# A change to a kernel

A Trainium2 kernel in Tile for eight cores. Each change is traced through the code before it is run; then its result is given, and at the end why.

## The inputs

From the reference program:

~~~python
kernel_name = 'mk_seq_preln_d1_jaxref_r8_f7ae14'
_drawn_inputs = setup_float32
def setup_float32(seed: int=0):
    np.random.seed(seed)
    _w = jnp.asarray
    def _L0_attn_setup():
        import jax, jax.numpy as jnp
        import numpy as np
        DIM = 128
        HEADS = 16
        NEG = 10000000000.0
        def split_heads(v, heads):
            b, s, d = v.shape
            hd = d // heads
            v = v.reshape(b, s, hd, heads)
            return jnp.transpose(v, (0, 3, 1, 2))
        def merge_heads(v):
            b, h, s, hd = v.shape
            v = jnp.transpose(v, (0, 2, 3, 1))
            return v.reshape(b, s, h * hd)
        key = jax.random.key(0)
        kx, kq, kk, kv, ko = jax.random.split(key, 5)
        x = jax.random.normal(kx, (2, 256, DIM), dtype=jnp.float32)
        qw = 0.05 * jax.random.normal(kq, (DIM, DIM), dtype=jnp.float32)
        kw = 0.05 * jax.random.normal(kk, (DIM, DIM), dtype=jnp.float32)
        vw = 0.05 * jax.random.normal(kv, (DIM, DIM), dtype=jnp.float32)
        ow = 0.05 * jax.random.normal(ko, (DIM, DIM), dtype=jnp.float32)
        return {'x': x, 'qw': qw, 'kw': kw, 'vw': vw, 'ow': ow}
    _L0_attn_in = _L0_attn_setup()
    def _L0_ffn_setup():
        import jax, jax.numpy as jnp
        import numpy as np
        D_MODEL, D_FF, N_EXPERTS, TOP_K = (128, 512, 8, 2)
        B, S = (2, 256)
        key = jax.random.key(0)
        ks = jax.random.split(key, 7)
        scale = 0.02
        return {'x': jax.random.normal(ks[0], (B, S, D_MODEL), dtype=jnp.float32), 'W1': jax.random.normal(ks[1], (N_EXPERTS, D_MODEL, D_FF), dtype=jnp.float32) * scale, 'b1': jnp.zeros((N_EXPERTS, D_FF), dtype=jnp.float32), 'W2': jax.random.normal(ks[2], (N_EXPERTS, D_FF, D_MODEL), dtype=jnp.float32) * scale, 'b2': jnp.zeros((N_EXPERTS, D_MODEL), dtype=jnp.float32), 'Wg': jax.random.normal(ks[3], (D_MODEL, N_EXPERTS), dtype=jnp.float32) * scale, 'bg': jnp.zeros((N_EXPERTS,), dtype=jnp.float32)}
    _L0_ffn_in = _L0_ffn_setup()
    _d = {'L0_attn_x': _L0_attn_in['x'], 'L0_attn_qw': _L0_attn_in['qw'], 'L0_attn_kw': _L0_attn_in['kw'], 'L0_attn_vw': _L0_attn_in['vw'], 'L0_attn_ow': _L0_attn_in['ow'], 'L0_ffn_W1': _L0_ffn_in['W1'], 'L0_ffn_b1': _L0_ffn_in['b1'], 'L0_ffn_W2': _L0_ffn_in['W2'], 'L0_ffn_b2': _L0_ffn_in['b2'], 'L0_ffn_Wg': _L0_ffn_in['Wg'], 'L0_ffn_bg': _L0_ffn_in['bg']}
    _x0 = _d['L0_attn_x']
    _d['L0_attn_x'] = jax.random.normal(jax.random.fold_in(jax.random.key(0), 1), (4, 512, 128), dtype=_x0.dtype)
    del _x0
    return _d
def setup_float32(seed=0):
    import zlib
    import numpy as np
    out = dict(_drawn_inputs(seed))
    spreads = {'L0_ffn_b1': (0.0, 0.461), 'L0_ffn_b2': (0.0, 0.1), 'L0_ffn_bg': (0.0, 0.1)}
    factors = {'L0_attn_qw': 8.0, 'L0_attn_kw': 8.0}
    for name, (base, spread) in spreads.items():
        noise = np.random.default_rng([zlib.crc32(name.encode()), seed]).standard_normal(out[name].shape)
        drawn = base * np.exp(spread * noise) if base else spread * noise
        out[name] = jnp.asarray(drawn.astype(out[name].dtype))
    for name, factor in factors.items():
        out[name] = (out[name] * factor).astype(out[name].dtype)
    return out
def setup_inputs():
    return {k: jnp.asarray(v).astype(jnp.bfloat16) for k, v in setup_float32(0).items()}
~~~

## The kernel

This version passes the check below.

~~~python
import contextlib
import numpy as np
import ml_dtypes
import concourse.bass as bass
from concourse import mybir
from concourse.libnrt import (
    PhysicalAddress,
    get_dma_mask_from_physical,
    logical_to_physical_core_id,
)
BF = mybir.dt.bfloat16
F32 = mybir.dt.float32
AF = mybir.ActivationFunctionType
OP = mybir.AluOpType
ET = mybir.EngineType
H, HD, E = 16, 8, 8
EPS = 1e-5
def bc(ap, dim, n):
    shape = list(ap.shape)
    shape[dim] = n
    return ap.broadcast_to(shape)
def input_shard_spec():
    return {"L0_attn_x": (("core_a", "core_b"), None, None)}
def _masks():
    m = np.zeros((2, 128, 64), dtype=np.float32)
    pk = np.arange(64)[:, None]
    pq = np.arange(64)[None, :]
    for own in range(2):
        for kp in range(2):
            keep = (2 * pk + kp) <= (2 * pq + own)
            m[own, kp * 64 : (kp + 1) * 64] = np.where(keep, 3.0e38, 0.0)
    return m
def _masks_1():
    m = np.zeros((2, 128, 3, 32), dtype=np.float32)
    row = np.arange(128)[:, None]
    pk, kp = row // 64 * 32 + row % 32, row // 32 % 2
    pq = np.arange(32)[None, :]
    for own in range(2):
        up = np.where(2 * pk + kp <= 2 * (32 + pq) + own, 3.0e38, 0.0)
        lo = np.where(2 * (row % 32) + kp <= 2 * pq + own, 3.0e38, 0.0)
        m[own, :, 0], m[own, :, 1], m[own, :, 2] = up, up, lo
    return np.concatenate([_masks(), m.reshape(2, 128, 96)], axis=2).astype(ml_dtypes.bfloat16)
def _masks_q():
    m = np.zeros((2, 128, 2, 2, 128), dtype=np.float32)
    pq = np.arange(128)[:, None]
    k = np.arange(128)[None, :]
    order = ((k % 64, k // 64), (k // 64 * 32 + k % 32, k // 32 % 2))
    for own in range(2):
        for j, (pk, kp) in enumerate(order):
            for b in range(2):
                keep = 2 * (64 * b + pk) + kp <= 2 * pq + own
                m[own, :, j, b] = np.where(keep, 3.0e38, -3.0e38)
    return m.astype(ml_dtypes.bfloat16)
LO, HI = 1.0e-30, 1.0e30
def _head_mask():
    s = 1.0 / np.sqrt(np.float32(128.0))
    r = np.arange(128)
    m = np.zeros((128, 4), dtype=np.float32)
    m[r, (r % 32) // 8] = s
    return m
def kernel(tc, ins, outs):
    nc = tc.nc
    x = ins["L0_attn_x"]
    out = outs[0]
    mask_d = nc.inline_tensor(_masks_1(), name="mask_c")
    maskq_d = nc.inline_tensor(_masks_q(), name="maskq_c")
    ident_d = nc.inline_tensor(np.eye(128, dtype=np.float32).astype(ml_dtypes.bfloat16), name="ident_c")
    cst = np.zeros((128, 24), dtype=np.float32)
    cst[:, 0:8] = -np.arange(8, dtype=np.float32) * 2.0 ** -21
    cst[:, 8:16] = np.where(np.arange(8) % 2 == 0, 1.0, 0.5)
    cst[:, 16:20] = _head_mask()
    cst[:, 21] = np.e
    cst[0:8, 20] = np.where(np.arange(8) % 2 == 0, 1.0, 2.0)
    cst_d = nc.inline_tensor(cst, name="const_c")
    zero_d = nc.inline_tensor(np.zeros((1, 4104), dtype=ml_dtypes.bfloat16), name="zero_c")
    with contextlib.ExitStack() as es:
        sb = es.enter_context(tc.sbuf_pool(name="sb", bufs=1))
        ps = es.enter_context(tc.psum_pool(name="ps", bufs=3))
        pm = es.enter_context(tc.psum_pool(name="pm", bufs=2))
        _body(tc, nc, ins, x, out, (mask_d, maskq_d), ident_d, cst_d, zero_d, es, sb, ps, pm)
def _body(tc, nc, ins, x, out, masks_d, ident_d, cst_d, zero_d, es, sb, ps, pm):
    es.enter_context(tc.manual_schedule(engines={ET.PE, ET.Activation, ET.DVE, ET.Pool, ET.SP}))
    mask_d, maskq_d = masks_d
    V_, S_, G_, T_, Y_ = nc.vector, nc.scalar, nc.gpsimd, nc.tensor, nc.sync
    turn = [0]
    def stile(shape, dt, name):
        turn[0] += 1
        return ps.tile(shape, dt, name=name, offset=4096 * ((turn[0] - 1) % 3), bufs=1)
    x_all = [sb.tile([128, 2, 128], BF, name=f"x_all{j}") for j in range(2)]
    xv = x[0].rearrange("(j p r) d -> j p r d", j=2, p=128, r=2)
    wk = sb.tile([128, 128], BF, name="wk")
    wq = sb.tile([128, 128], BF, name="wq")
    wv = sb.tile([128, 128], BF, name="wv")
    wo = sb.tile([128, 128], BF, name="wo")
    ident = sb.tile([128, 128], BF, name="ident")
    cg = sb.tile([128, 24], F32, name="cg")
    mask = sb.tile([128, 160], BF, name="mask")
    maskq = sb.tile([128, 2, 256], BF, name="maskq")
    x_own = sb.tile([128, 2, 128], BF, name="x_own")
    w1 = sb.tile([128, E, 512], BF, name="w1")
    w1b = sb.tile([128, E, 512], BF, name="w1b")
    wg = sb.tile([128, 8], BF, name="wg")
    wgb = sb.tile([128, 8], BF, name="wgb")
    w2 = sb.tile([128, E, 4, 128], BF, name="w2")
    b2 = sb.tile([128, E, 128], BF, name="b2")
    b2o = sb.tile([128, 128], BF, name="b2o")
    b2x = sb.tile([128, 4, 128], BF, name="b2x")
    w1v = ins["L0_ffn_W1"][:, :, :].rearrange("e d f -> d e f")
    hm = cg[:, 16:20]
    Y_.dma_start(out=x_all[0][:], in_=xv[0])
    S_.dma_start(out=x_all[1][:], in_=xv[1])
    G_.dma_start(out=ident[:], in_=ident_d[:])
    Y_.dma_start(out=wk[:], in_=ins["L0_attn_kw"][:, :])
    S_.dma_start(out=wq[:], in_=ins["L0_attn_qw"][:, :])
    G_.dma_start(out=cg[:], in_=cst_d[:])
    S_.preload_act_table_set("natural_log_exp_and_others")
    par = T_.partition_id() % 2
    Y_.dma_start(out=wv[:], in_=ins["L0_attn_vw"][:, :])
    G_.dma_start(out=wg[1:128, :], in_=ins["L0_ffn_Wg"][1:128, :])
    G_.dma_start(out=wg[0:1, :], in_=ins["L0_ffn_bg"][:].rearrange("(o e) -> o e", o=1))
    G_.memset(wgb[0:1, :], 0.0)
    G_.dma_start(out=wgb[1:128, :], in_=bc(ins["L0_ffn_Wg"][0:1, :], 0, 127))
    par_s = Y_.partition_id() % 2
    Y_.dma_start(out=mask[:], in_=mask_d[bass.ds(par_s, 1)].rearrange("o p q -> (o p) q"))
    xo = x[0].rearrange("(j p r) d -> r p j d", j=2, p=128, r=2)
    def big(hlf):
        e4 = slice(1 - hlf, 8, 2)
        Y_.dma_start(out=w1[1:128, e4, :], in_=w1v[1:128, e4, :])
        Y_.dma_start(out=w1b[1:128, e4, :], in_=bc(w1v[0:1, e4, :], 0, 127))
    def late_loads():
        Y_.dma_start(out=b2[0:1], in_=ins["L0_ffn_b2"][:, :].rearrange("(o e) d -> o e d", o=1))
        Y_.dma_start(out=w1[0:1, :, :], in_=ins["L0_ffn_b1"][:, :].rearrange("(o e) f -> o e f", o=1))
        Y_.dma_start(out=w1b[0:1, :, :], in_=zero_d[:, 0:4096].rearrange("o (e f) -> o e f", e=8))
        big(0)
        Y_.dma_start(out=b2p[0:8, :], in_=ins["L0_ffn_b2"][:, :])
        Y_.dma_start(out=x_own[:], in_=xo[bass.ds(par_s, 1)].rearrange("o p j d -> (o p) j d"))
        Y_.dma_start(out=wo[:], in_=ins["L0_attn_ow"][:, :])
        big(1)
        Y_.dma_start(out=w2[:], in_=ins["L0_ffn_W2"][:, :, :].rearrange("e (p f) d -> p e f d", f=4))
        Y_.dma_start(out=maskq[:], in_=maskq_d[bass.ds(par_s, 1)].rearrange("o q j b k -> (o q) j (b k)"))
    warm = sb.tile([128, 512], BF, name="warm")
    KT = sb.tile([128, 4, 128], BF, name="KT")
    combz = sb.tile([128, 128], BF, name="combz")
    combb = sb.tile([128, 128], BF, name="combb")
    b2p = sb.tile([128, 128], BF, name="b2p")
    x1b = sb.tile([128, 128], F32, name="x1b")
    V = sb.tile([128, 4, H, 9], BF, name="V")
    P0 = [sb.tile([128, 4, 256], BF, name=f"P0_{r}") for r in range(4)]
    P1 = [sb.tile([128, 2, 448], BF, name=f"P1_{r}") for r in range(8)]
    D1 = [sb.tile([128, 2, 320], BF, name=f"D1_{r}") for r in range(4)]
    KX = sb.tile([128, 2, 2, 128], BF, name="KX")
    VX = sb.tile([128, 4, 4, 18], BF, name="VX")
    G = sb.tile([128, 4, 2, 2, 128], BF, name="G")
    xn2 = [sb.tile([128, 128], BF, name=f"xn2_{j}") for j in range(2)]
    ones = sb.tile([128, 128], BF, name="ones")
    epsc = sb.tile([128, 1], F32, name="epsc")
    mh = sb.tile([128, 1], F32, name="mh")
    V_.memset(warm[:], 0.0)
    V_.memset(epsc[:], EPS)
    V_.memset(mh[:], -0.5)
    wps = stile([128, 2, 512], F32, "wps")
    def dummy(n, cols=512):
        for _ in range(n):
            T_.matmul(wps[:, 0, 0:cols], warm[:, 0:128], warm[:, 0:cols], start=True, stop=True)
    dummy(5)
    for t in P0:
        V_.memset(t[:, :, 0:64], 0.0)
    for t in P1:
        V_.memset(t[:, :, 0:32], 0.0)
    V_.memset(V[:, :, :, 8:9], 1.0)
    for j in range(2):
        V_.memset(xn2[j][:, 0:1], 1.0)
    V_.memset(b2[:], 0.0)
    V_.memset(ones[:], 1.0)
    V_.memset(b2p[:], 0.0)
    late_loads()
    xT = sb.tile([128, 4, 128], BF, name="xT")
    Qx = [sb.tile([128, 4, 128], BF, name=f"Qx{j}") for j in range(2)]
    wq_p = sb.tile([128, 128], BF, name="wqp")
    wk_p = sb.tile([128, 128], BF, name="wkp")
    wv_p = wv[:].rearrange("k (d h) -> k h d", h=H)
    mv = [sb.tile([128, 2, 2], F32, name=f"mv{j}") for j in range(2)]
    rs = [sb.tile([128, 2, 1], F32, name=f"rs{j}") for j in range(2)]
    xn = [sb.tile([128, 2, 128], BF, name=f"xn{j}") for j in range(2)]
    def stats(j):
        st = sb.tile([128, 2, 6], F32, name=f"st{j}")
        for r in range(2):
            V_.bn_stats(st[:, r, :], x_all[j][:, r, :])
        for r in range(2):
            V_.bn_aggr(mv[j][:, r, :], st[:, r, :])
        for r in (slice(0, 1), slice(1, 2)) if j == 0 else (slice(0, 2),):
            S_.activation(rs[j][:, r], mv[j][:, r, 1:2], AF.Ln, bias=epsc[:], scale=1.0)
        for r in (slice(0, 1), slice(1, 2)) if j == 0 else (slice(0, 2),):
            S_.activation(rs[j][:, r], rs[j][:, r], AF.Exp, scale=-0.5)
    def norm(j, r, eng=V_):
        eng.tensor_scalar(xn[j][:, r, :], x_all[j][:, r, :], mv[j][:, r, 0:1], rs[j][:, r, :], OP.subtract, OP.mult)
    def trans(j):
        pt_ = stile([128, 2048], BF, "pt")
        pt = pt_[:, 0:256].rearrange("p (r q) -> p r q", r=2)
        for r in range(2):
            T_.transpose(pt[:, r, :], xn[j][:, r, :], ident[:])
        return pt
    def xt_evac(pt):
        V_.tensor_copy(
            xT[:, 2:4, :].rearrange("d b (h r q) -> d r (b h) q", h=2, r=2),
            pt.rearrange("d r (c q) -> d r c q", c=4),
        )
    def kq_mm(j):
        if j == 0:
            pq = pm.tile([128, 512], F32, name="pq", tag="m")[:]
            pk = pm.tile([128, 512], F32, name="pk", tag="m")[:]
        else:
            pkq = pm.tile([128, 512], F32, name="pkq", tag="m")
            pk, pq = pkq[:, 0:256], pkq[:, 256:384]
        if j == 0:
            own = xT[:, 0:2, bass.ds(par * 64, 64)]
        else:
            own = xT[:, 2:4, :].rearrange("d b (h w) -> d (b h) w", h=2)[:, :, bass.ds(par * 32, 32)]
        T_.matmul(pq[:, 0:128], wq_p[:], own)
        T_.matmul(pk[:, 0:256], wk_p[:], xT[:, 2 * j : 2 * j + 2, :])
        return pk, pq
    def k_evac(eng, j, pk):
        eng(KT[:, 2 * j : 2 * j + 2, :], pk[:, 0:256].rearrange("p (b k) -> p b k", b=2))
    def q_evac(j, pq, i0, n):
        V_.tensor_tensor(
            Qx[j][:, i0 : i0 + n, :],
            bc(pq[:, 0:128].unsqueeze(1), 1, n),
            bc(hm[:, i0 : i0 + n].unsqueeze(2), 2, 128),
            OP.mult,
        )
    def v_mm(j):
        pv = pm.tile([128, 4, 128], F32, name="pv", tag="m")
        for b in range(2):
            T_.matmul(pv[:, b, :], xT[:, 2 * j + b, :], wv_p)
        if j:
            for b in range(2):
                T_.matmul(pv[:, 2 + b, :], xT[:].rearrange("d b k -> d (b k)")[:, 128 * b + 192 : 128 * b + 320], wv_p)
        return pv
    def v_evac(j, pv):
        V_.tensor_copy(
            V[:, 2 * j : 2 * j + 2, :, 0:8].rearrange("k b h d -> k (b h) d"),
            pv[:, 0:2, :].rearrange("k b (h d) -> k (b h) d", d=8),
        )
    def vx_evac(pv, n):
        k = slice(64 * n, 64 * n + 64)
        V_.tensor_copy(
            VX[k, :, :, 9 * n : 9 * n + 8],
            pv[k, 2 * n : 2 * n + 2, :].rearrange("k b (c n i d) -> k (b c) n i d", c=2, n=2, d=8)[:, :, n],
        )
    def kx():
        for g in range(4):
            k = slice(32 * g, 32 * g + 32)
            V_.tensor_copy(KX[k, g // 2, :, 64 * (g % 2) : 64 * (g % 2) + 64], KT[k, 2:4, 0:64])
    attn = [sb.tile([128, 128], BF, name=f"attn{j}") for j in range(2)]
    rounds = [(0, gp, ip) for ip in range(2) for gp in range(2)] + [(1, gp, i) for i in range(4) for gp in range(2)]
    O = [None, None]
    m1 = mask[:, 0:64].unsqueeze(1)
    mU = mask[:, 64:96].unsqueeze(1)
    mBP = mask[:, 96:160].rearrange("k (s q) -> k s q", s=2).unsqueeze(1)
    def S1(dst, g, i, j, blk, q0):
        T_.matmul(
            dst,
            KT[32 * g : 32 * g + 32, blk, :],
            Qx[j][32 * g : 32 * g + 32, i, q0:128],
            start=True,
            stop=True,
            skip_group_check=True,
        )
    def S_tiles(warmup):
        s = [stile([128, 2, 512], F32, "s") for _ in range(2)]
        for _ in range(warmup):
            T_.matmul(s[0][:, 0, :], warm[:, 0:128], warm[:], start=True, stop=True, skip_group_check=True)
        return s
    def S(r, s=None):
        j, _, ip = rounds[r]
        s = s or S_tiles(0)
        if j == 0:
            for i2 in range(2):
                for blk, c0, q0, n in ((0, 64, 0, 128), (1, 0, 64, 64)):
                    for g in range(4):
                        c = 192 * i2 + c0
                        S1(s[g // 2][:, g % 2, c : c + n], g, 2 * ip + i2, 0, blk, q0)
        else:
            for blk, c0, q0, n in ((2, 0, 32, 96), (0, 96, 0, 128), (1, 224, 0, 128), (3, 352, 96, 32)):
                for g in range(4):
                    S1(s[g // 2][:, g % 2, c0 : c0 + n], g, ip, 1, blk, q0)
            for c in range(2):
                for b in range(2):
                    T_.matmul(s[c][:, b, 384:416], KX[:, c, b, :], Qx[1][:, ip, 64 * b : 64 * b + 32],
                              start=True, stop=True, skip_group_check=True)
        return s
    def ex(r, s):
        j = rounds[r][0]
        if j == 0:
            S_.activation(
                P0[r][:].rearrange("k (g i) c -> k g i c", g=2)[:, :, :, 64:256],
                s[:, :, 0:384].rearrange("k g (i c) -> k g i c", i=2),
                AF.Exp,
            )
        else:
            S_.activation(P1[r - 4][:, :, 32:448], s[:, :, 0:416], AF.Exp)
    def mk(r):
        if r < 4:
            dv = P0[r][:, :, 64:192].rearrange("k h (s q) -> k h s q", s=2)
            V_.tensor_tensor(dv, dv, bc(bc(m1.unsqueeze(1), 1, 4), 2, 2), OP.min)
        else:
            t, d = P1[r - 4], D1[r % 4]
            V_.tensor_tensor(
                d[:, :, 96:288].rearrange("k n (s q) -> k n s q", s=2)[:, :, :, 0:32],
                t[:, :, 384:448].rearrange("k n (s q) -> k n s q", s=2),
                bc(mBP, 1, 2),
                OP.min,
            )
            V_.tensor_tensor(t[:, :, 32:64], t[:, :, 32:64], bc(mU, 1, 2), OP.min)
    O_bank = []
    def o_new():
        O_bank.append(pm.tile([128, 512], F32, name="O", tag="m"))
        return O_bank[-1][:, 0 : 9 * H].rearrange("q (h d) -> q h d", h=H)
    def keep_warm(n):
        for _ in range(n):
            T_.matmul(O_bank[-1][:, 144:512], warm[:, 0:128], warm[:, 144:512], start=True, stop=True,
                      skip_group_check=True)
    def PV(r):
        j, gp, ip = rounds[r]
        if O[j] is None:
            O[j] = o_new()
        if j == 0:
            todo = [((2 * gp + gg) * 4 + 2 * ip + i2, P0[r][:, gg * 2 + i2, :], ((0, 128), (1, 0)))
                    for gg in range(2) for i2 in range(2)]
        else:
            d = D1[r % 4]
            todo = []
            for gg in range(2):
                t = P1[r - 4][:, gg]
                for n, (blk, st) in enumerate(
                    ((0, t[:, 128:256]), (1, t[:, 256:384]), (3, d[:, gg, 0:128]), (2, t[:, 0:128]))
                ):
                    hh = (2 * gp + gg) * 4 + ip
                    T_.matmul(O[1][:, hh, :], st, V[:, blk, hh, :], start=(n == 0 and gg == 0), stop=False,
                              skip_group_check=True)
            for b in range(2):
                hh = 8 * gp + ip
                T_.matmul(O[1][:, hh : hh + 5 : 4, :], d[:, b, 192 - 64 * b : 320 - 64 * b], VX[:, 2 * b + gp, ip, :],
                          start=False, stop=(b == 1), skip_group_check=True)
        for hh, p, blks in todo:
            for n, (blk, c) in enumerate(blks):
                T_.matmul(O[j][:, hh, :], p[:, c : c + 128], V[:, blk, hh, :],
                          start=(n == 0), stop=(n == len(blks) - 1))
    rc = [sb.tile([128, H, 1], F32, name=f"rc{j}") for j in range(2)]
    def fin_a(j):
        V_.reciprocal(rc[j][:], O[j][:, :, 8:9])
    def fin_b(j):
        V_.tensor_tensor(
            attn[j][:].rearrange("q (d h) -> q h d", h=H), O[j][:, :, 0:8], bc(rc[j][:], 2, 8), OP.mult
        )
    x1 = [sb.tile([128, 128], F32, name=f"x1_{j}") for j in range(2)]
    xn2T = [sb.tile([128, 128], BF, name=f"xn2T{j}") for j in range(2)]
    comb = [sb.tile([128, 8], F32, name=f"comb{j}") for j in range(2)]
    atS = [sb.tile([128, 128], BF, name=f"atS{j}") for j in range(2)]
    mv2 = [sb.tile([128, 2], F32, name=f"mv2{j}") for j in range(2)]
    rs2 = [sb.tile([128, 1], F32, name=f"rs2{j}") for j in range(2)]
    def small(j, shape, dt, name):
        return pm.tile(shape, dt, name=name, tag="m")
    def mid_t(j, warmup=0):
        at = small(j, [128, 512], BF, "at")
        for n in range(warmup):
            T_.transpose(at[:, 128 + 128 * n : 256 + 128 * n], warm[:, 0:128], ident[:])
        T_.transpose(at[:, 0:128], attn[j][:], ident[:])
        return lambda: V_.tensor_copy(atS[j][:], at[:, 0:128])
    pos = [None, None]
    def mid_p(j):
        pos[j] = small(j, [128, 512], F32, "po")
        T_.matmul(pos[j][:, 0:128], atS[j][:], wo[:])
    st2 = [sb.tile([128, 6], F32, name=f"st2{j}") for j in range(2)]
    def mid_o1(j):
        V_.tensor_tensor(x1[j][:], pos[j][:, 0:128], x_own[:, j, :], OP.add)
        V_.bn_stats(st2[j][:], x1[j][:])
    def mid_o2(j):
        V_.bn_aggr(mv2[j][:], st2[j][:])
        V_.tensor_scalar(rs2[j][:], mv2[j][:, 1:2], EPS, None, OP.add)
        if not j:
            mid_r(j)
    def mid_o_gate():
        gate_wc(0)
        V_.tensor_tensor(x1[1][:], pos[1][:, 0:128], x_own[:, 1, :], OP.add)
        gate_wc(1)
        V_.bn_stats(st2[1][:], x1[1][:])
        gate_wc(2)
        V_.bn_aggr(mv2[1][:], st2[1][:])
        V_.tensor_scalar(rs2[1][:], mv2[1][:, 1:2], EPS, None, OP.add)
        gate_wc(3)
        gate_wc(4)
        gate_wc(5)
    def mid_o(j):
        mid_o1(j)
        mid_o2(j)
    def mid_r(j):
        G_.tensor_tensor(rs2[j][:], rs2[j][:], mh[:], OP.pow)
    def mid_n(j):
        V_.tensor_scalar(xn2[j][:, 1:128], x1[j][:, 1:128], mv2[j][:, 0:1], rs2[j][:], OP.subtract, OP.mult)
    xts = [None, None]
    def mid_xt(j, bank=None):
        if bank is None:
            xts[j] = small(j, [128, 128], BF, "xt")
        else:
            xts[j] = ps.tile([128, 128], BF, name="xtb", offset=2048 * bank, bufs=1)
        T_.transpose(xts[j][:], xn2[j][:], ident[:])
    def mid_xe(j):
        V_.tensor_copy(xn2T[j][:], xts[j][:])
    def mid_x(j):
        mid_xt(j)
        mid_xe(j)
    L = [sb.tile([128, 8], F32, name=f"L{j}") for j in range(2)]
    t8 = [sb.tile([128, 8], F32, name=f"t8{j}") for j in range(2)]
    gb = [sb.tile([128, 1], F32, name=f"gb{j}") for j in range(2)]
    th = [sb.tile([128, 8], F32, name=f"th{j}") for j in range(2)]
    gps = [None, None]
    def gate_mm(j, dst=None):
        gps[j] = small(j, [128, 40], F32, "gp") if dst is None else dst
        T_.matmul(gps[j][:, 0:8], xn2T[j][:], wg[:])
    def gate_l(j):
        V_.tensor_tensor(L[j][:], gps[j][:, 0:8], cg[:, 0:8], OP.add)
    def gate_a(j):
        V_.max(t8[j][:], L[j][:])
        G_.tensor_scalar(gb[j][:], t8[j][:, 0:1], t8[j][:, 1:2], -0.5, OP.add, OP.mult)
    def gate_t(j):
        S_.activation(th[j][:], L[j][:], AF.Tanh, bias=gb[j][:], scale=1.0)
    cT = sb.tile([128, 128], BF, name="cT")
    cZ = sb.tile([128, 128], BF, name="cZ")
    cmb = [sb.tile([128, 8], F32, name=f"cm{j}") for j in range(2)]
    def gate_c(j, doubled):
        c = cmb[j]
        G_.tensor_scalar(c[:], L[j][:], t8[j][:, 1:2], 0.5, OP.is_ge, OP.mult)
        if doubled:
            G_.tensor_tensor(c[:], c[:], cg[:, 8:16], OP.mult)
    def gate_u(j):
        u = sb.tile([128, 8], F32, name=f"cu{j}")
        G_.tensor_scalar(u[:], th[j][:], 1.0, None, OP.add)
        G_.tensor_tensor(comb[j][:], u[:], cmb[j][:], OP.mult)
        if j:
            G_.tensor_tensor(combb[:, 0:8], u[:], cmb[j][:], OP.mult)
    gs = sb.tile([128, 1], F32, name="gs")
    ge = sb.tile([128, 2], F32, name="ge")
    gw = sb.tile([128, 2], F32, name="gw")
    gab = sb.tile([128, 2, 8], F32, name="gab")
    def gate_w():
        V_.max(t8[0][:], L[0][:])
        V_.tensor_tensor(ge[:, 0:1], t8[0][:, 1:2], t8[0][:, 0:1], OP.subtract)
        G_.tensor_tensor(ge[:, 1:2], cg[:, 21:22], ge[:, 0:1], OP.pow)
    def gate_wc(step):
        if step == 0:
            V_.tensor_scalar(gs[:], ge[:, 1:2], 1.0, None, OP.add)
        elif step == 1:
            V_.reciprocal(gw[:, 0:1], gs[:])
        elif step == 2:
            V_.tensor_tensor(gw[:, 1:2], ge[:, 1:2], gw[:, 0:1], OP.mult)
        elif step < 5:
            n = step - 3
            V_.tensor_scalar(gab[:, n], L[0][:], t8[0][:, n : n + 1], gw[:, n : n + 1], OP.is_ge, OP.mult)
        else:
            V_.tensor_tensor(combz[:, 0:8], gab[:, 0], gab[:, 1], OP.max)
            V_.tensor_tensor(comb[0][:], gab[:, 0], gab[:, 1], OP.max)
    def gate_b(j, doubled):
        gate_c(j, doubled)
        gate_u(j)
    ok = [sb.tile([128, 2, H], BF, name=f"ok{j}") for j in range(2)]
    okc = sb.tile([128, 2 * H], BF, name="okc")
    cnt = sb.tile([1, 1], mybir.dt.int32, name="cnt")
    def ok_rows(j):
        r = rc[j][:].rearrange("q h o -> q (h o)")
        G_.tensor_scalar(ok[j][:, 0], r, 1.0 / HI, None, OP.is_gt)
        G_.tensor_scalar(ok[j][:, 1], r, 1.0 / LO, None, OP.is_lt)
        G_.tensor_tensor(okc[:, j * H : (j + 1) * H], ok[j][:, 0], ok[j][:, 1], OP.mult)
    def ok_count(dst):
        T_.matmul(dst, ones[:], okc[:], start=True, stop=True, skip_group_check=True)
    def ok_sum(dst):
        with nc.allow_low_precision(reason="a count of at most 4096"):
            V_.reduce_sum(out=cnt[:], in_=dst, axis=mybir.AxisListType.X)
    def load_ok(engines):
        return nc.values_load(
            cnt[0:1, 0:1], engines=engines, skip_runtime_bounds_check_because="it is only compared, never an address"
        )
    def attn_max(j):
        O[j] = o_new()
        nb = 2 + 2 * j
        for hh in range(H):
            g, i = hh // 4, hh % 4
            sq = stile([128, 2, 512], F32, "sq")[:, 0, 0 : nb * 128]
            T_.matmul(sq, Qx[j][32 * g : 32 * g + 32, i, :], KT[32 * g : 32 * g + 32, 0:nb, :])
            sm = sb.tile([128, 512], F32, name="sm", tag="sm", bufs=2)[:, 0 : nb * 128]
            n0 = 256 * j
            if j:
                V_.tensor_copy(sm[:, 0:n0], sq[:, 0:n0])
            V_.tensor_tensor(sm[:, n0 : n0 + 256], sq[:, n0 : n0 + 256], maskq[:, j], OP.min)
            mx = sb.tile([128, 1], F32, name="mx", tag="mx", bufs=2)
            V_.reduce_max(out=mx[:], in_=sm, axis=mybir.AxisListType.X)
            V_.tensor_scalar(mx[:], mx[:], -1.0, None, OP.mult)
            pr = sb.tile([128, 512], BF, name="pr", tag="pr", bufs=2)
            S_.activation(pr[:, 0 : nb * 128], sm, AF.Exp, bias=mx[:])
            pT = stile([128, 2048], BF, "pT")
            for b in range(nb):
                T_.transpose(pT[:, b * 128 : (b + 1) * 128], pr[:, b * 128 : (b + 1) * 128], ident[:])
            pS = sb.tile([128, 512], BF, name="pS", tag="pS", bufs=2)
            V_.tensor_copy(pS[:, 0 : nb * 128], pT[:, 0 : nb * 128])
            for b in range(nb):
                T_.matmul(O[j][:, hh, :], pS[:, b * 128 : (b + 1) * 128], V[:, b, hh, :],
                          start=(b == 0), stop=(b == nb - 1))
    res = [sb.tile([128, 128], BF, name=f"res{j}") for j in range(2)]
    def h_new():
        return stile([128, 2, 4, 128], F32, "h")
    def h1_mm(j, h, ei, e):
        for f in range(4):
            T_.matmul(h[:, ei, f, :], w1[:, e, f::4], xn2T[j][:])
    def h_mm(j, es_):
        h = h_new()
        for ei, e in enumerate(es_):
            h1_mm(j, h, ei, e)
        return h
    def gelu(h, k, n):
        a = sb.tile([128, n, 4, 128], BF, name="ag", tag=f"ag{n}", bufs=6)
        S_.activation(a[:], h[:, k : k + n], AF.Gelu)
        return a
    def silu_t(h):
        a = sb.tile([128, 2, 4, 128], BF, name="at", tag="at", bufs=2)
        S_.activation(a[:], h[:], AF.Silu)
        return a
    def tanh(h, k):
        t = sb.tile([128, 4, 128], BF, name="t", tag="t", bufs=4)
        S_.activation(t[:], h[:, k], AF.Tanh, scale=0.5)
        return t
    def silu(t, h, k):
        a = sb.tile([128, 4, 128], BF, name="as", tag="as", bufs=8)
        V_.scalar_tensor_tensor(a[:], t[:], 1.0, h[:, k], OP.add, OP.mult)
        return a
    def y_new(bank=None):
        if bank is None:
            return pm.tile([128, 4, 128], F32, name="y", tag="m")
        return ps.tile([128, 4, 128], F32, name="yb", offset=2048 * bank, bufs=1)
    def y_bank(j, es_, doubled=False, bank=None, bias=True):
        y = y_new(bank)
        if bias:
            y_b2(j, y, es_, 0, doubled)
        return y
    def y_b2(j, y, es_, k, doubled=False):
        n = len(es_)
        b = b2x[:, es_[0] // 2 : es_[0] // 2 + n, :] if doubled else b2[:, es_[0] : es_[-1] + 1 : 2, :]
        T_.matmul(y[:, k : k + n, :], xn2T[j][:], b, start=True, stop=False, skip_group_check=True)
    def y_mm(y, a, e, start=False):
        for f in range(4):
            T_.matmul(y, a[:, f, :], w2[:, e, f, :], start=(start and f == 0), stop=(f == 3), skip_group_check=True)
    def y_acc(j, y, k, e, src, dst):
        if src is None:
            V_.tensor_scalar(dst[:], y[:, k, :], comb[j][:, e : e + 1], None, OP.mult)
        else:
            V_.scalar_tensor_tensor(dst[:], y[:, k, :], comb[j][:, e : e + 1], src[:], OP.mult, OP.add)
    prods = []
    def y_prod(j, y, es_):
        p = sb.tile([128, 4, 128], F32, name=f"p{len(prods)}")
        st = es_[1] - es_[0]
        cm = comb[j][:, es_[0] : es_[-1] + 1 : st]
        V_.tensor_tensor(p[:], y[:], bc(cm.unsqueeze(2), 2, 128), OP.mult)
        prods.append(p)
        return p
    def y_prod_act(j, y, es_):
        p = sb.tile([128, 4, 128], F32, name=f"p{len(prods)}")
        for k, e in enumerate(es_):
            S_.activation(p[:, k], y[:, k], AF.Copy, scale=comb[j][:, e : e + 1])
        prods.append(p)
        return p
    def p0_add(a, b):
        G_.tensor_tensor(a, a, b, OP.add)
    def wsub(e, eng=G_):
        eng.tensor_tensor(w1[:, e, :], w1[:, e, :], w1b[:, e, :], OP.subtract)
    stats(0)
    G_.tensor_copy(wk_p[:].rearrange("k (h d) -> k h d", h=H), wk[:].rearrange("k (d h) -> k h d", h=H))
    G_.tensor_copy(wq_p[:].rearrange("k (h d) -> k h d", h=H), wq[:].rearrange("k (d h) -> k h d", h=H))
    G_.memset(KX[:], 0.0)
    G_.memset(G[:].bitcast(F32), 0.0)
    G_.memset(VX[:], 0.0)
    G_.memset(VX[0:64, :, :, 8:9], 1.0)
    G_.memset(VX[64:128, :, :, 17:18], 1.0)
    for t in D1:
        G_.memset(t[:].bitcast(F32), 0.0)
    G_.memset(b2o[:], 0.0)
    G_.memset(combb[:], 0.0)
    G_.memset(combz[:], 0.0)
    cc = es.enter_context(tc.collective(replica_groups=[list(range(8))], shared_outs=[G[:]], sems=2))
    G_.tensor_tensor(wg[:], wg[:], wgb[:], OP.subtract)
    for e in (1, 3, 5):
        wsub(e)
    stats(1)
    norm(0, 0)
    norm(0, 1)
    pt0 = [pm.tile([128, 1024], BF, name="pt0", tag="m")[:, 0:128], stile([128, 2048], BF, "pt0")[:, 0:128]]
    for r in range(2):
        T_.transpose(pt0[r], xn[0][:, r, :], ident[:])
    norm(1, 0)
    for r, copy in ((0, S_.copy), (1, V_.tensor_copy)):
        copy(xT[:, 0:2, 64 * r : 64 * r + 64], pt0[r].rearrange("d (b q) -> d b q", b=2))
    dummy(1)
    pk0, pq0 = kq_mm(0)
    norm(1, 1)
    k_evac(S_.copy, 0, pk0)
    q_evac(0, pq0, 0, 1)
    q_evac(0, pq0, 1, 1)
    pt1 = trans(1)
    s = {}
    dummy(1)
    s[0], s[1] = S(0)
    xt_evac(pt1)
    pv0 = v_mm(0)
    q_evac(0, pq0, 2, 2)
    ex(0, s[0])
    v_evac(0, pv0)
    pk1, pq1 = kq_mm(1)
    mk(0)
    ex(1, s[1])
    s[2], s[3] = S(2)
    O[0] = o_new()
    keep_warm(2)
    PV(0)
    keep_warm(3)
    k_evac(V_.tensor_copy, 1, pk1)
    q_evac(1, pq1, 0, 2)
    kx()
    ex(2, s[2])
    ex(3, s[3])
    s[4], s[5] = S(4)
    mk(1)
    PV(1)
    keep_warm(1)
    mk(2)
    PV(2)
    mk(3)
    PV(3)
    q_evac(1, pq1, 2, 2)
    ex(4, s[4])
    s[6], s[7] = S(6)
    pv1 = v_mm(1)
    fin_a(0)
    fin_b(0)
    e_at = mid_t(0)
    e_at()
    v_evac(1, pv1)
    vx_evac(pv1, 0)
    ex(5, s[5])
    ex(6, s[6])
    s8 = S_tiles(1)
    mid_p(0)
    s[8], s[9] = S(8, s8)
    mid_o1(0)
    vx_evac(pv1, 1)
    mk(4)
    mid_o2(0)
    ex(7, s[7])
    ex(8, s[8])
    s[10], s[11] = S(10)
    PV(4)
    mk(5)
    PV(5)
    mk(6)
    PV(6)
    wsub(7)
    wsub(0)
    wsub(2)
    mk(7)
    mid_n(0)
    mid_xt(0)
    PV(7)
    mk(8)
    ex(9, s[9])
    mid_xe(0)
    PV(8)
    mk(9)
    V_.tensor_scalar(b2o[0:8], b2p[0:8], cg[0:8, 20:21], None, OP.mult)
    gate_mm(0)
    hA = h_new()
    h1_mm(0, hA, 0, 1)
    PV(9)
    h1_mm(0, hA, 1, 3)
    ex(10, s[10])
    mk(10)
    PV(10)
    ex(11, s[11])
    mk(11)
    PV(11)
    wsub(4, V_)
    wsub(6, V_)
    hB = h_mm(0, (5, 7))
    fin_a(1)
    gate_l(0)
    fin_b(1)
    gate_w()
    a13 = silu_t(hA)
    e_at = mid_t(1)
    hC = h_new()
    h1_mm(0, hC, 0, 0)
    e_at()
    a57 = silu_t(hB)
    mid_p(1)
    h1_mm(0, hC, 1, 2)
    y0a = y_bank(0, (1, 3, 5, 7), bias=False)
    y_mm(y0a[:, 0], a13[:, 0], 1, True)
    y_mm(y0a[:, 1], a13[:, 1], 3, True)
    mid_o_gate()
    mid_r(1)
    ok_rows(0)
    ok_rows(1)
    hD = h_mm(0, (4, 6))
    a0 = gelu(hC, 0, 1)
    a2 = gelu(hC, 1, 1)
    y_mm(y0a[:, 2], a57[:, 0], 5, True)
    y_mm(y0a[:, 3], a57[:, 1], 7, True)
    T_.matmul(pos[1][:, 128:256], combz[:], ident[:], start=True, stop=True, skip_group_check=True)
    mid_n(1)
    V_.tensor_copy(cZ[:], pos[1][:, 128:256])
    a46 = gelu(hD, 0, 2)
    mid_xt(1, 2)
    mid_xe(1)
    y0b = y_bank(0, (0, 2, 4, 6), bank=3, bias=False)
    y_mm(y0b[:, 0], a0[:, 0], 0, True)
    T_.matmul(pos[1][:, 256:384], cZ[:], b2p[:], start=True, stop=True, skip_group_check=True)
    gate_mm(1, pos[1][:, 384:424])
    p0a = y_prod(0, y0a, (1, 3, 5, 7))
    gate_l(1)
    V_.tensor_tensor(x1b[:], pos[1][:, 256:384], x1[0][:], OP.add)
    def h1(e, bank):
        h = ps.tile([128, 1, 4, 128], F32, name=f"h{e}", offset=2048 * bank, bufs=1)
        h1_mm(1, h, 0, e)
        return h
    p0b = sb.tile([128, 4, 128], F32, name="p0b")
    def prod2(y, k, e0):
        cm = comb[0][:, e0 : e0 + 3 : 2]
        V_.tensor_tensor(p0b[:, k : k + 2], y[:, k : k + 2], bc(cm.unsqueeze(2), 2, 128), OP.mult)
    def y_pair(y, e0):
        p = sb.tile([128, 2, 128], BF, name=f"pp{e0}")
        cm = comb[1][:, e0 : e0 + 3 : 2]
        V_.tensor_tensor(p[:], y[:, 0:2], bc(cm.unsqueeze(2), 2, 128), OP.mult)
        return p
    def y_one(y, e, eng):
        p = sb.tile([128, 1, 128], BF, name=f"po{e}")
        c = comb[1][:, e : e + 1]
        if eng is S_:
            S_.activation(p[:, 0], y, AF.Copy, scale=c)
        else:
            V_.tensor_scalar(p[:, 0], y, c, None, OP.mult)
        return p
    h = {}
    h[1] = h1(1, 2)
    h[3] = h1(3, 4)
    t1 = tanh(h[1], 0)
    y_mm(y0b[:, 1], a2[:, 0], 2, True)
    h[5] = h1(5, 5)
    h[7] = h1(7, 0)
    p0_add(p0a[:, 0:2], p0a[:, 2:4])
    gate_a(1)
    ok_count(gps[1][:, 8:40])
    prod2(y0b, 0, 0)
    gate_c(1, True)
    t3 = tanh(h[3], 0)
    gate_t(1)
    a1 = silu(t1, h[1], 0)
    t5 = tanh(h[5], 0)
    t7 = tanh(h[7], 0)
    p0_add(p0a[:, 0], x1b[:])
    gate_u(1)
    p0_add(p0a[:, 0:2], p0b[:, 0:2])
    h[0] = h1(0, 1)
    y_mm(y0b[:, 2], a46[:, 0], 4, True)
    y_mm(y0b[:, 3], a46[:, 1], 6, True)
    a3 = silu(t3, h[3], 0)
    prod2(y0b, 2, 4)
    ok_sum(gps[1][0:1, 8:40])
    p0_add(p0a[:, 0:2], p0b[:, 2:4])
    G_.tensor_tensor(res[0][:], p0a[:, 0], p0a[:, 1], OP.add)
    h[2] = h1(2, 2)
    a5 = silu(t5, h[5], 0)
    g0 = gelu(h[0], 0, 1)
    y13 = y_bank(1, (1, 3), bias=False)
    y_mm(y13[:, 0], a1, 1, True)
    h[4] = h1(4, 4)
    y_mm(y13[:, 1], a3, 3, True)
    h[6] = h1(6, 3)
    R = small(1, [128, 512], F32, "R")
    def r_sum(p, first, last):
        m = p.shape[1]
        for n in range(m):
            T_.matmul(R[:, 0:128], ident[:], p[:, n], start=(first and n == 0), stop=(last and n == m - 1),
                      skip_group_check=True)
    T_.matmul(R[:, 128:256], combb[:], ident[:], start=True, stop=True, skip_group_check=True)
    a7 = silu(t7, h[7], 0)
    g2 = gelu(h[2], 0, 1)
    g4 = gelu(h[4], 0, 1)
    g6 = gelu(h[6], 0, 1)
    V_.tensor_copy(cT[:], R[:, 128:256])
    p13 = y_pair(y13, 1)
    y02 = y_bank(1, (0, 2), bank=1, bias=False)
    y5 = y_bank(1, (5,), bank=5, bias=False)
    y7 = y_bank(1, (7,), bank=0, bias=False)
    y_mm(y02[:, 0], g0[:, 0], 0, True)
    y_mm(y5[:, 0], a5, 5, True)
    y_mm(y02[:, 1], g2[:, 0], 2, True)
    y_mm(y7[:, 0], a7, 7, True)
    p02 = y_pair(y02, 0)
    p5 = y_one(y5[:, 0], 5, V_)
    p7 = y_one(y7[:, 0], 7, S_)
    y4 = y_bank(1, (4,), bank=2, bias=False)
    y_mm(y4[:, 0], g4[:, 0], 4, True)
    T_.matmul(R[:, 0:128], cT[:], b2o[:], start=True, stop=False, skip_group_check=True)
    y6 = y_bank(1, (6,), bank=4, bias=False)
    y_mm(y6[:, 0], g6[:, 0], 6, True)
    p4 = y_one(y4[:, 0], 4, S_)
    r_sum(p13, False, False)
    r_sum(p02, False, False)
    r_sum(p7, False, False)
    r_sum(p5, False, False)
    r_sum(p4, False, True)
    cA = sb.tile([128, 128], F32, name="cA")
    n_ok = load_ok([ET.PE, ET.Activation, ET.DVE, ET.Pool])
    y_acc(1, y6, 0, 6, x1[1], cA)
    V_.tensor_tensor(res[1][:], R[:, 0:128], cA[:], OP.add)
    with tc.If(n_ok < 4096, preferred_fallthrough_block=False):
        wf = small(0, [128, 512], F32, "wf")
        for _ in range(12):
            T_.matmul(wf[:], warm[:, 0:128], warm[:])
        V_.memset(b2x[:], 0.0)
        V_.tensor_scalar(b2x[0:1], b2[0:1, 1::2, :], 2.0, None, OP.mult)
        for j in range(2):
            attn_max(j)
            fin_a(j)
            fin_b(j)
        for j in range(2):
            mid_t(j)()
            mid_p(j)
            mid_o(j)
            if j:
                mid_r(j)
            mid_n(j)
            mid_x(j)
            gate_mm(j)
            gate_l(j)
            gate_a(j)
            gate_t(j)
            gate_b(j, True)
            acc = x1[j]
            for ep in range(4):
                es_ = (ep // 2 * 4 + ep % 2, ep // 2 * 4 + ep % 2 + 2)
                h = h_mm(j, es_)
                if es_[0] % 2:
                    a = [silu(tanh(h, k), h, k)[:] for k in range(2)]
                else:
                    ag = gelu(h, 0, 2)
                    a = [ag[:, k] for k in range(2)]
                y = y_bank(j, es_, es_[0] % 2 == 1)
                for k in range(2):
                    y_mm(y[:, k], a[k], es_[k])
                for k in range(2):
                    d = sb.tile([128, 128], F32, name="fa", tag="fa", bufs=3)
                    y_acc(j, y, k, es_[k], acc, d)
                    acc = d
            G_.tensor_copy(res[j][:], acc[:])
    for arm in tc.SwitchCoreId([ET.Pool], n=512):
        rank = arm.logical % 8
        tgt = logical_to_physical_core_id(arm.logical - rank, arm.node_id_4, trn_type="TRN2")
        dmask = get_dma_mask_from_physical(arm.pa.phys, tgt)
        engs = [k for k in range(16) if dmask >> k & 1][:8]
        dmask = sum(1 << k for k in engs)
        pa = PhysicalAddress.from_phys(tgt, node_id=arm.node_id_4)
        for j in range(2):
            cc.remote_dma(
                G[:, rank // 2, j, rank % 2, :],
                res[j][:],
                remote_sem=cc.sems[j],
                pid=pa.pnc,
                routing_id=pa.rid,
                dma_engine_mask=dmask,
            )
        if rank == 0:
            for j in range(2):
                cc.wait_inc(cc.sems[j], 64, acquire=[G[:, :, j, :, :]])
    ov = out[:, :, :].rearrange("b (j p r) d -> j p b r d", j=2, p=128, r=2)
    for j in range(2):
        Y_.dma_start(out=ov[j], in_=G[:, :, j, :, :])
~~~

## The check

Each version is built for the chip and then run in the instruction-level simulator with its race detector on. The run must end, and the outputs must be finite and agree with the reference within bounds. A version can fail by a data race, a semaphore race, a deadlock, NaN or inf, wrong values, a read of memory that it has not written, or a refusal by the build. The simulator fills memory that was never written with NaN and refuses most reads of bytes that still belong to an earlier tile. Tile gives a tile its slot at its first write; tiles of one tag take their slots in the order in which the code first writes them, while other ready work may be reordered; a deadlock over slots is found when the kernel is built.

## Change 1, to the kernel above

~~~diff
--- before.py
+++ after.py
@@ -195,7 +195,7 @@
     def norm(j, r, eng=V_):
         eng.tensor_scalar(xn[j][:, r, :], x_all[j][:, r, :], mv[j][:, r, 0:1], rs[j][:, r, :], OP.subtract, OP.mult)
     def trans(j):
-        pt_ = stile([128, 2048], BF, "pt")
+        pt_ = stile([128, 1024], BF, "pt")
         pt = pt_[:, 0:256].rearrange("p (r q) -> p r q", r=2)
         for r in range(2):
             T_.transpose(pt[:, r, :], xn[j][:, r, :], ident[:])
@@ -217,7 +217,12 @@
         else:
             own = xT[:, 2:4, :].rearrange("d b (h w) -> d (b h) w", h=2)[:, :, bass.ds(par * 32, 32)]
         T_.matmul(pq[:, 0:128], wq_p[:], own)
-        T_.matmul(pk[:, 0:256], wk_p[:], xT[:, 2 * j : 2 * j + 2, :])
+        if j == 0:
+            pk = [pk, ps.tile([128, 512], F32, name="pk1", offset=2048 * 5, bufs=1)[:]]
+            for b in range(2):
+                T_.matmul(pk[b][:, 0:128], wk_p[:], xT[:, b, :])
+        else:
+            T_.matmul(pk[:, 0:256], wk_p[:], xT[:, 2 * j : 2 * j + 2, :])
         return pk, pq
     def k_evac(eng, j, pk):
         eng(KT[:, 2 * j : 2 * j + 2, :], pk[:, 0:256].rearrange("p (b k) -> p b k", b=2))
@@ -275,8 +280,8 @@
         j, _, ip = rounds[r]
         s = s or S_tiles(0)
         if j == 0:
-            for i2 in range(2):
-                for blk, c0, q0, n in ((0, 64, 0, 128), (1, 0, 64, 64)):
+            for blk, c0, q0, n in ((0, 64, 0, 128), (1, 0, 64, 64)):
+                for i2 in range(2):
                     for g in range(4):
                         c = 192 * i2 + c0
                         S1(s[g // 2][:, g % 2, c : c + n], g, 2 * ip + i2, 0, blk, q0)
@@ -600,7 +605,8 @@
     dummy(1)
     pk0, pq0 = kq_mm(0)
     norm(1, 1)
-    k_evac(S_.copy, 0, pk0)
+    for b in range(2):
+        S_.copy(KT[:, b, :], pk0[b][:, 0:128])
     q_evac(0, pq0, 0, 1)
     q_evac(0, pq0, 1, 1)
     pt1 = trans(1)
~~~

### Trace

1. The hunks, in order.
 - `trans`: the tile `pt` goes from `[128, 2048]` BF (4096 bytes, two banks) to `[128, 1024]` BF (2048 bytes, one bank).
 - `kq_mm`: for j == 0, `pk` becomes a list of the pm tile (tag "m") and a new ps tile `pk1` at offset 2048 * 5. One matmul of 256 columns becomes two of 128.
 - `S`: for j == 0, the `i2` and `blk` loops trade places.
 - Main sequence: `k_evac(S_.copy, 0, pk0)` becomes two ACT copies, `S_.copy(KT[:, b, :], pk0[b][:, 0:128])`.
 No hand-written semaphore changes.

2. The ps layout by turn. `stile` puts turn t at `4096 * ((turn[0] - 1) % 3)`.
 - Turn 1 is `wps`, banks 0-1.
 - Turn 2 is the second `pt0`, banks 2-3.
 - Turn 3 is `pt` from `trans(1)`, offset 8192. It used to cover banks 4-5 and now covers bytes 8192 to 10239, bank 4.
 - Turns 4 and 5 are the tiles of `S(0)`, banks 0-1 and 2-3.
 - Turns 6 and 7 are the tiles of `S(2)`, banks 4-5 and 0-1.
 `pk1` covers 10240 to 12287, bank 5, which ends exactly where turn 3's old extent ended. The pool keeps its 12288 bytes, six banks, and pm holds the other two. No space is added.

3. Does the smaller `pt` still hold what is read? `pt_[:, 0:256]` is 512 bytes. The transposes write `pt[:, r, :]` for r = 0, 1, each 128 elements at columns 0 and 128, and `xt_evac` reads the same 256. The second half was never touched. The rescue code uses its own `pT` of 2048 elements, not this one. Closed by the slice `0:256`.

4. Can `pk1` overlap a live tile? Before `kq_mm(0)` only turns 1 and 2 have been handed out, so bank 5 has no earlier owner. `trans(1)` comes later and stays in bank 4. The next owner of bank 5 is turn 6, `s[2]`. Its first write is the first matmul of `S(2)`, after `v_mm(0)` and `kq_mm(1)` on PE. It has to wait for the release of `pt` (last reader `xt_evac` on DVE) and of `pk1` (last reader the b = 1 copy on ACT). The two-bank tile therefore follows two one-bank owners.

5. Could those waits form a cycle?
 - ACT runs the two copies before `ex(0, s[0])`, and the copies need only the two k matmuls, which sit ahead of `trans(1)` on PE.
 - DVE runs `q_evac(0, pq0, 0, 1)`, `q_evac(0, pq0, 1, 1)`, then `xt_evac`, which needs the transposes, also ahead of `S(0)` on PE.
 - Nothing among them needs `S(2)`.
 So turn 6 becomes free. Turn 7 needs `s[0]` released by `ex(0)`, which needs `S(0)`, earlier on PE; that edge is unchanged.

6. The pm tag "m". For j == 0 the calls are still `pq` then `pk`, and the first writes are still the `pq` matmul and then the b = 0 matmul into `pk[0]`. Order in the tag: `pt0`, `pq`, `pk`, `pv`, with two slots. `pk` waits for `pt0`, whose reader is `S_.copy` into `xT`, and that already comes before `kq_mm(0)`. The next tile, `pv`, needs a slot from `pq` or `pk`. `pq` ends with `q_evac(0, pq0, 2, 2)` on DVE, which does not depend on `v_mm(0)`; `pk` ends with the b = 0 copy on ACT. No new tile enters this tag, since `pk1` is in ps. No slot deadlock appears.

7. The new matmuls. The stationary operand is `wk_p[:]`, [128, 128] BF. The moving operand is `xT[:, b, :]`, [128, 128] BF, b = 0 and 1. The output is `pk[b][:, 0:128]`, F32, 512 bytes in one bank. They pass no start or stop flag, just as the replaced matmul did. Could a default that accumulates onto stale data matter? Bank 5 has no earlier write by this kernel, so an accumulating default would be wrong there. But the `pq` matmul and the rescue code's `T_.matmul(wf[:], warm[:, 0:128], warm[:])` rely on the same call form as a single complete product, and `mid_p` writes `po` that way once per reused slot and reads the plain product. The default is a self-contained group, so each new matmul overwrites.

8. Who writes `xT[:, b, :]` before these reads? The loop with `S_.copy` and `V_.tensor_copy` writes `xT[:, 0:2, 64 * r : 64 * r + 64]` for r = 0, 1, both blocks and all 128 columns, before `kq_mm(0)`. Each b needs both writers, and Tile inserts both waits.

9. The evacuation. Old: `KT[:, 0:2, :]` from columns `(b k)`. New: `KT[:, 0, :]` from `pk[0][:, 0:128]`, `KT[:, 1, :]` from `pk[1][:, 0:128]`. The old columns 128:256 held the b = 1 product, so contents match. The ACT operands are PSUM F32 in and SBUF BF out, which the Trainium skill allows. `k_evac` is now called only with j = 1, where `kq_mm` still returns the slice `pkq[:, 0:256]`, not a list, so its `pk[:, 0:256]` indexing works. `pk0` has no other reader.

10. PSUM collisions. The b = 1 matmul may run while ACT reads `pk[0]`. The Trainium skill's PSUM page says two engines collide in one bank and quadrant; here they are in a pm bank and in bank 5. `trans(1)` writes bank 4 while ACT may still read bank 5, also different banks. With the old `pt` extent `pk1` would have shared its bytes; the first hunk removes that. Within one bank, Tile orders the matmul before the copy.

11. The loop swap in `S`. For ip = 0 the trips run: blk 0, i2 = 0, columns 64 to 191; blk 0, i2 = 1, columns 256 to 383; blk 1, i2 = 0, columns 0 to 63; blk 1, i2 = 1, columns 192 to 255. Together they cover 0 to 383, which is what `ex` reads in `s[:, :, 0:384]`. Every one has `start=True, stop=True`, so clearing the bank's written bits harms no open sum: data stays, and no later matmul adds.

12. Row tiles. `S1` takes `KT[32g:32g+32]`, so g picks the row tile, and the destination `s[g // 2][:, g % 2]` gives each g its own bank. PSUM's warning is about different row tiles writing one bank at the same time. After the swap each bank still receives only its own g within one call of `S`: g = 0..3 map to four distinct banks at every trip, so neighbours on PE in that call never share one. `Qx[0]` index `2 * ip + i2` reaches 1 in `S(0)`, both written by the two earlier `q_evac` calls, and 3 in `S(2)`, written by `q_evac(0, pq0, 2, 2)`. That call is on DVE behind `xt_evac` and needs nothing from `S(2)`.

13. Weighing. No hunk yields an unwritten read, a shared bank or a waiting cycle. The riskiest new access is the write of `pk1` in bank 5 beside `pt`. It closes with `stile([128, 1024], BF, "pt")`, which leaves bank 5 free, and with the early ACT copies that release it before `S(2)`. The forecast is that the version passes.

Verdict before the run: it passes the check (chance of passing: 93 in 100).

### Result

The version passed the check.

## Why change 1 passed

A near version deadlocked:

~~~text
concourse.bass_interp.DeadlockException: Deadlock detected!
Tile pk1_312 (needed by I-314, InstMatmult from kernel.py::223) is waiting for a slot of tag 'offset=2048 bytes=2048 bufs=1 align_bytes=32' of pool 'ps' (bufs=1); live tiles on the bytes of that tag's free slots: wps_175.
If tiles on the same bytes must be live at the same time, give one of them other bytes, for example with offset= or a larger ring window.
Core 0, ins I-317, InstTensorCopy from kernel.py::609 deadlocked waiting for instruction I-314, InstMatmult from kernel.py::223 to complete in instruction I-317
[cut]
~~~

From that version to this one:

~~~diff
--- before.py
+++ after.py
@@ -196,5 +196,5 @@
         eng.tensor_scalar(xn[j][:, r, :], x_all[j][:, r, :], mv[j][:, r, 0:1], rs[j][:, r, :], OP.subtract, OP.mult)
     def trans(j):
-        pt_ = stile([128, 2048], BF, "pt")
+        pt_ = stile([128, 1024], BF, "pt")
         pt = pt_[:, 0:256].rearrange("p (r q) -> p r q", r=2)
         for r in range(2):
@@ -219,5 +219,5 @@
         T_.matmul(pq[:, 0:128], wq_p[:], own)
         if j == 0:
-            pk = [pk, ps.tile([128, 512], F32, name="pk1", offset=2048, bufs=1)[:]]
+            pk = [pk, ps.tile([128, 512], F32, name="pk1", offset=2048 * 5, bufs=1)[:]]
             for b in range(2):
                 T_.matmul(pk[b][:, 0:128], wk_p[:], xT[:, b, :])
~~~

The place where it could most easily have broken is the bank given to `pk1`. In the near version it stood at `offset=2048`, bank 1, the second bank of `wps`, a tile of two banks at offset 0. The message names this: `pk1_312`, needed by matmul I-314, waits for a slot and the live tile is `wps_175`. From the code, `wps` stays live because a further `dummy(1)` follows `pt1 = trans(1)` on PE, behind the `kq_mm(0)` matmuls. PE is in the `manual_schedule` engines, so the release of `wps` waited for a matmul queued behind the one that waited for that release. I-317, the copy waiting on I-314, is only the consequence.

The line `offset=2048 * 5` puts `pk1` at bytes 10240 to 12287, bank 5. Before `kq_mm(0)` only turns 1 and 2 of `stile` exist, banks 0 to 3, so nothing is live there. The next two-bank tile on it is turn 6, the first of `S(2)`. It needs the ACT copies into `KT`, which depend on nothing later on PE. The deciding rule, from the message and the code: a tile's first write waits for the live tiles on its bytes, and no release may depend on later work of the same in-order queue.

On a chip. No chip run of this version is shown, and a pass in the simulator leaves that open.

The trace in hindsight. The forecast was right. Step 4 decided it: bank 5 has no earlier owner, and step 5 closes the wait of turn 6, since the ACT copies need only matmuls ahead of it. The near version's failure, a `wps` kept live by a later `dummy(1)`, was not examined, but step 2 places `wps` in banks 0-1, clear of bank 5.

Step 7 is false where "the rescue code's `T_.matmul(wf[:], warm[:, 0:128], warm[:])` rely on the same call form": `wf` is written 12 times and never read, so nothing relies on its value. Its reading of the default flags is an inference from other calls; the pass settles it for the simulator. The pass also settles the slot doubts of steps 5 and 6.

To carry over. When a new PSUM tile is placed by a fixed offset in a hand-ordered schedule, list the tiles written earlier on those bytes and check that each one's last use stands ahead of the new tile's first write on the same queue or, on another queue, needs nothing queued behind that write.
